# A change to a kernel

A Trainium2 kernel in raw Bass. Each change is traced through the code before it is run; then its result is given, and at the end why.

## The inputs

The reference program's inputs, by name, type and shape:

~~~text
x: float32 [8, 256, 256]
ctx_2048: float32 [8, 77, 512]
mask_BxS2_ik0: int32 [8, 77]
mask_BxS2_if0: int32 [8, 77]
L0_xattn_b: float32 [1]
L0_ffn_gate_w: float32 [256, 8]
L0_ffn_Wg: float32 [8, 256, 704]
L0_ffn_Wu: float32 [8, 256, 704]
L0_ffn_Wd: float32 [8, 704, 256]
L0_ffn_Sg: float32 [256, 352]
L0_ffn_Su: float32 [256, 352]
L0_ffn_Sd: float32 [352, 256]
L1_xattn_W_in: float32 [256, 256]
L1_xattn_b_in: float32 [256]
L1_xattn_g_res: float32 [256]
L1_xattn_g_init: float32 [512]
L1_ffn_gate_w: float32 [32, 256]
L1_ffn_e_bias: float32 [32]
L1_ffn_up_w: float32 [32, 128, 256]
L1_ffn_down_w: float32 [32, 256, 128]
L1_ffn_shared_up_w: float32 [512, 256]
L1_ffn_shared_down_w: float32 [256, 512]
~~~

## The kernel

This version passes the check below. Parts that the changes do not touch are left out, as marked.

~~~python
from contextlib import ExitStack
import numpy as np
import concourse.bass as bass
from concourse import mybir
F32 = mybir.dt.float32
BF16 = mybir.dt.bfloat16
I32 = mybir.dt.int32
U32 = mybir.dt.uint32
ALU = mybir.AluOpType
ACT = mybir.ActivationFunctionType
AX = mybir.AxisListType
P = 128
B, S, D = 8, 256, 256
NT = B * S // P
NG = NT // 4
GB = (0, 4, 8, 12, NT)
NR = len(GB) - 1
# ... lines 18 to 23 stand in the diff
WSH = 4 * IS0 + 3 * D
SC = 4
TOPK = 6
RW = 300
RW0, TRASH0 = D + 4, NBLK * P + P
RK, RC, RT6 = D, D + 8, D + 40
NB1 = (B * S * TOPK + E1 * (P - 1)) // P
TRASH = P * P + P
LOW = -3.0e38
EARLY = 12
LATE = NT - EARLY
EPS = 1e-5
RSQ_MAGIC = 1597463007.0
RSQ_SCALE = 64.0 / 9.0
CHAIN = 9
CI = 0
CL = CI + P
CT = CL + 77
CT2 = CT + 77
CIO = CT2 + 512
CTC = CIO + NBLK
CJ = CTC + 2
# ... lines 46 to 51 left out
def shape_constants():
    c = np.zeros((P, NC_ + RW), np.float32)
    c[:, CI:CI + P] = np.eye(P, dtype=np.float32)
    eps = np.float32(0.001)
    dt = -np.log(-np.expm1(-eps), dtype=np.float32)
    a = np.exp(-dt, dtype=np.float32)
    b = np.exp(-eps, dtype=np.float32)
    j = np.arange(KV)
    gap = j[None, :] - j[:, None]
    low = np.where(gap >= 0, np.float64(a) ** np.maximum(gap, 0), 0.0) * np.float64(b)
    c[:KV, CL:CL + KV] = np.where(low < 1e-37, 0.0, low)
    c[:KV, CT:CT + KV] = gap >= 0
    t = np.arange(S)
    for k in range(2):
        c[:, CT2 + k * S:CT2 + (k + 1) * S] = (np.arange(P)[:, None] + k * P) <= t[None, :]
        c[:, CTC + k] = np.arange(P) + k * P
    c[:, CIO:CIO + NBLK] = np.arange(NBLK)
    c[:, CJ] = np.arange(P)
    c[:, CTR:CTR + P] = np.arange(P)[:, None] < np.arange(P)[None, :]
    c[:, CIM:CIM + 16] = np.arange(16) * P
    e = np.arange(8)
    c[:, CLO:CLO + 64] = (e[None, :] < e[:, None]).reshape(-1)
    c[:, CT0:CT0 + NT] = (np.arange(NT)[None, :] * P + np.arange(P)[:, None]) * 2 + TRASH0
    c[:, CT6:CT6 + NT] = (np.arange(NT)[None, :] * P + np.arange(P)[:, None]) * TOPK + TRASH
    return c
class Queue:
    def __init__(self, sem):
        self.sem, self.count, self.items, self.met = sem, 0, [], {}
    def __call__(self, fn, *after, sig=True):
        for w in after:
# ... lines 82 to 84 left out
            if self.met.get(sem.name, 0) < value:
                self.met[sem.name] = value
                self.items.append((None, sem, value))
        self.items.append((fn, self.sem if sig else None, 1))
        if sig:
            self.count += 1
        return (self.sem, self.count)
    def wait(self, w):
        sem, value = w
        if self.met.get(sem.name, 0) < value:
            self.met[sem.name] = value
            self.items.append((None, sem, value))
    def dma(self, fn, sem, value, *after):
        self(fn, *after, sig=False)
        self.items[-1] = (fn, sem, 16)
        return (sem, value)
    def begin(self, n):
        self.number, self.outer, self.parts, self.ends = n, self.items, [], []
        self.at = self.count, dict(self.met)
    def part(self, skipped=0):
        self.count, self.met, self.items = self.at[0], dict(self.at[1]), []
        if skipped:
            self.wait((self.sem, self.count))
            self.items.append((lambda e: e.nop(), self.sem, skipped))
            self.count += skipped
    def keep(self, limit):
        self.parts.append((limit, self.items))
        self.ends.append((self.count, self.met))
    def join(self):
        self.items = self.outer + [(self.number, None, self.parts)]
        self.met = {k: min(m.get(k, 0) for c, m in self.ends) for k in self.ends[0][1]}
    def run(self, eng, items):
        for fn, sem, value in items:
# ... lines 118 to 125 left out
    def choose(self, eng, n, parts):
        limit, items = parts[0]
        if len(parts) == 1:
            self.run(eng, items)
            return
        with eng.If(n <= limit):
            self.run(eng, items)
        with eng.Else():
            self.choose(eng, n, parts[1:])
    def issue(self, eng):
        self.run(eng, self.items)
def build(nc, x, ctxt, mask, plT, b0, gate0, w0, w0s, winT, b_in, g_res, g_init, gate1, e_bias, w1, consts, out):
# ... lines 138 to 144 left out
    with ExitStack() as st:
        def alloc(st, name, shape, dt=F32):
            return st.enter_context(nc.sbuf_tensor(name, shape, dt))
        def sb(name, shape, dt=F32):
            return alloc(st, name, shape, dt)
        def sem(name):
            return st.enter_context(nc.semaphore(name))
        pe, act, dve, pool, sp = (Queue(sem("s_" + n)) for n in ("pe", "act", "dve", "pool", "sp"))
        X = sb("X", [P, NT, D])
        CC = sb("CC", [P, NC_])
# ... lines 155 to 171 left out
        XT = sb("XT", [P, 2, 2, P])
        XTR = sb("XTR", [P, 2, 2, P])
        M8 = sb("M8", [P, 8])
        RD = sb("RD", [P, 8])
        PR = sb("PR", [P, 2, NT])
        SLOT = sb("SLOT", [P, 2, NT], U32)
        TAB = sb("TAB", [1, NBLK + 1], I32)
        PB = st.enter_context(nc.psum_tensor("PB", [P, 8, 512], F32))
        s_x = [sem(f"s_x{i}") for i in range(NG)]
        s_in = {n: sem("s_in_" + n) for n in ("cc", "b0", "ctx0", "ctx1", "mask", "pl", "sm", "gi", "bin", "win", "ws", "w5", "w4", "dp")}
        s_w = [sem(f"s_w{i}") for i in range(4)]
        s_w1 = [sem(f"s_w1{i}") for i in range(5)]
        s_row = [sem(f"s_row{i}") for i in range(NR)]
        s_pad = sem("s_pad")
        s_xb = [sem(f"s_xb{i}") for i in range(6)]
        s_yb = [sem(f"s_yb{i}") for i in range(16)]
        s_y6 = [sem(f"s_y6{i}") for i in range(11)]
        s_xs = [sem(f"s_xs{i}") for i in range(3)]
        s_zero, s_spill, s_out = (sem(n) for n in ("s_zero", "s_spill", "s_out"))
        s_sc = [sem(f"s_sc{i}") for i in range(NG)]
        s_ga = [sem(f"s_ga{i}") for i in range(4)]
        ident = CC[:, CI:CI + P]
        one = ExitStack()
# ... lines 195 to 200 stand in the diff
        DPA = ROOM[0:KV + 1, 8320:10368].rearrange("k (b d) -> k b d", b=B)
        SELA = ROOM[0:KV + 1, 10368:12416]
        MB = ROOM[:, 12416:13032]
        SS = WK[:, 0:2 * NH * KV].rearrange("p (a h k) -> p a h k", a=2, h=NH)
        PT = WK[0:KV, 1232:2256]
        OT = WK[:, 2256:2512].rearrange("p (h d) -> p h d", h=NH)
        KB = WK[:, 2512:3744].rearrange("p (b c h k) -> p b c h k", b=2, c=2, h=4)
        VA = WK[0:KV, 3744:4272].rearrange("k (b h d) -> k b h d", b=2, h=NH)
        XN = WK[:, 4272:4784].rearrange("p (a d) -> p a d", a=2)
        MI = WK[:, 0:B * KV].bitcast(I32)
        XNA = BIG[:, 4, 0:NT * RW0].rearrange("p (t d) -> p t d", t=NT)
        PLT = WK[0:KV, 4784:4792]
        PLI = WK[0:KV, 4792:4800].bitcast(I32)
        GI = WK[0:KV, 4800:5056]
        def load(name, k, dst, src, q=sp, *after):
            return q.dma(lambda e: e.dma_start(dst, src), s_in[name], 16 * k, *after)
        t_x = [sp.dma(lambda e: e.dma_start(X[:, 0:4, :], xd[:, 0:4, :]), s_x[0], 16)] + [None] * (NG - 1)
        t_cc = load("cc", 1, CC[:], consts[:, 0:NC_])
        cxd = ctxt.rearrange("b k d -> k b d")
        t_mask = load("mask", 1, MI, mask.rearrange("b k -> (b k)").partition_broadcast(P), act)
        t_b0 = load("b0", 1, B0[:], b0.partition_broadcast(P))
        t_cx = [load("ctx0", 1, CX[:, 0:2, :], cxd[:, 0:2, :], act), load("ctx1", 1, CX[:, 2:B, :], cxd[:, 2:B, :], act)]
# ... lines 223 to 232 left out
        t_wsh = load("ws", 1, WS[:], w0s)
        t_w = [sp.dma(lambda e, j=j: e.dma_start(BIG[:, j, :], w0[j]), s_w[j], 16) for j in range(4)]
# ... lines 235 to 259 left out
        t_idb = dve(lambda e: e.tensor_copy(IDB[:], ident), t_cc)
# ... lines 261 to 282 left out
        def norm_steps(g, t, to, scale):
# ... lines 284 to 292 left out
            to[g] = t
# ... lines 294 to 322 left out
        def job_mark(k):
# ... lines 324 to 327 left out
            if k == 1:
                F["one"] = dve(lambda e: e.memset(SELA, 1.0))
        def job_cnt(q):
# ... lines 331 to 336 left out
            F["b7"] = dve(lambda e: e.tensor_scalar(s, PB[0:KV, 7, :], -1.0, 0.0, ALU.add, ALU.max), t, F["one"])
# ... lines 338 to 356 left out
        def job_dp(q):
# ... lines 358 to 360 left out
            F["b7"] = act(lambda e: e.activation(DPA[0:KV, 2 * q:2 * q + 2, :].rearrange("k b d -> k (b d)"),
                                                 PB[0:KV, 7, :], ACT.Copy), F[("dp", q)])
# ... lines 363 to 367 left out
        TK = [{} for _ in range(NT)]
        def tk(i, what):
            return TK[i].get(what) if 0 <= i < NT else None
        def att_keys(b):
# ... lines 372 to 374 left out
            for j in range(4):
                t2 = act(lambda e, j=j: e.activation(
                    KB[32 * j:32 * j + 32, b % 2, :, j, :],
                    PB[32 * j:32 * j + 32, 0, 0:160].rearrange("p (c k) -> p c k", c=2)[:, :, 0:KV], ACT.Copy),
                    t, t_kb0, tk(2 * b - 3, "L"))
            for i in (2 * b, 2 * b + 1):
                TK[i]["kb"] = F["kb"] = t2
        def att_values(b):
# ... lines 383 to 385 left out
            for i in (2 * b, 2 * b + 1):
                TK[i]["va"] = t3
        def att0(i):
            g = TK[i]
            g["xn"] = act(lambda e: e.activation(XN[:, i % 2, :], X[:, i, :], ACT.Identity, bias=BX[:, i:i + 1],
                                                 scale=R2[:, i:i + 1]), T_RS[i // 4], tk(i - 2, "tq"))
        def att1(i):
            g = TK[i]
            for c in range(2):
                g["tq"] = pe(lambda e, c=c: e.transpose(PB[:, 1, c * P:(c + 1) * P], XN[:, i % 2, c * P:(c + 1) * P],
                                                        ident), g["xn"], tk(i - 1, "xt"), F.get(("n2", 1)))
            g["xt"] = F["xt"] = act(lambda e: e.activation(XT[:, i % 2, :, :].rearrange("p c t -> p (c t)"), PB[:, 1, 0:D],
                                                 ACT.Copy), g["tq"], tk(i - 2, "L"))
            if i % 2 == 0:
                att_keys(i // 2)
        def att2(i):
            g, b = TK[i], i // 2
            for c in range(2):
                g["L"] = pe(lambda e, c=c: e.matmul(PB[:, 2 + c, 0:4 * KV], XT[:, i % 2, c, :],
                                                    KB[:, b % 2, c, :, :].rearrange("p h k -> p (h k)"),
                                                    start=True, stop=True),
                            g["xt"], g["kb"], tk(i - 1, "s1"))
# ... lines 408 to 418 left out
        def att2x(i):
            s = SS[:, i % 2, :, :]
            TK[i]["ex"] = act(lambda e: e.activation(s, s, ACT.Exp), TK[i]["s2"])
        def att3(i):
            g = TK[i]
            for h in range(NH):
                g["tp"] = pe(lambda e, h=h: e.transpose(PB[0:KV, 4 + h // 4, (h % 4) * P:(h % 4 + 1) * P],
                                                        SS[:, i % 2, h, :], ident), g["ex"], tk(i - 1, "pt"))
            g["pt"] = act(lambda e: e.activation(PT, PB[0:KV, 4:6, :].rearrange("p u c -> p (u c)"), ACT.Copy),
                          g["tp"], tk(i - 1, "pv"))
        def att4(i):
            g, b = TK[i], i // 2
            for h in range(NH):
                g["pv"] = pe(lambda e, h=h: e.matmul(PB[:, 6, h * 33:h * 33 + 33], PT[:, h * P:(h + 1) * P],
                                                     VA[:, b % 2, h, :], start=True, stop=True),
                             g["pt"], g["va"], tk(i - 1, "o1"))
# ... lines 435 to 444 left out
        def att5(i):
            TK[i]["st"] = stats(i, TK[i]["o2"])
# ... lines 447 to 454 left out
        def router2(i):
            g, k = N2[i], i % 2
            for c in range(2):
                t = pe(lambda e, c=c: e.transpose(PB[:, k, 256 + c * P:256 + (c + 1) * P],
                                                  XNA[:, i, c * P:(c + 1) * P], ident),
                       g["xn"], F["xt"] if k else F["kb"], n2(i - 2, "xt"))
            g["xt"] = F["n2", k] = act(lambda e: e.activation(XTR[:, k, :, :].rearrange("p c t -> p (c t)"),
                                                              PB[:, k, 256:512], ACT.Copy), t, n2(i - 2, "r"))
        def router3(i):
            for c in range(2):
                N2[i]["r"] = pe(lambda e, c=c: e.matmul(PB[:, 6, 264 + i * 8:264 + (i + 1) * 8], XTR[:, i % 2, c, :],
                                                        G0[:, c, :], start=(c == 0), stop=(c == 1)),
                                N2[i]["xt"], t_sm, F["o1"], Z.get("lg"))
        LG0 = WK[:, 0:128].rearrange("p (t e) -> p t e", t=NT)
        Z = {}
        def logits(lo, hi):
            if (lo, hi) not in Z:
                Z["lg"] = Z[lo, hi] = dve(lambda e: e.tensor_copy(
                    LG0[:, lo:hi, :], PB[:, 6, 264 + 8 * lo:264 + 8 * hi].rearrange("p (t e) -> p t e", e=8)),
                    N2[hi - 1]["r"])
            return Z[lo, hi]
# ... lines 476 to 485 left out
        for n in range(NT + 7):
# ... lines 487 to 512 left out
            if n % 4 == 3 and 4 <= n < NT + 4:
                behind.append(norm_steps(n // 4 - 1, TK[n - 4]["st"], T_R2, None))
# ... lines 515 to 522 left out
        t_att = TK[NT - 1]["st"]
        t_spill = [sp.dma(lambda e: e.dma_start(DS[0], DPA.rearrange("k b d -> k (b d)")), s_spill, 16, F["b7"], t_bin),
                   sp.dma(lambda e: e.dma_start(DS[1], SELA), s_spill, 32, F["sel"])][1]
        t_w.append(load("w5", 1, BIG[:, 5:8, :].rearrange("p e c -> p (e c)"),
                        w0[5:8].rearrange("e p c -> p e c"), sp, t_att, t_spill, t_zero, TK[NT - 1]["va"], F["mk"]))
# ... lines 528 to 545 left out
        def routing():
            for lo, hi in ((0, NT - 4), (NT - 4, NT)):
                t_lg = logits(lo, hi)
                for i in range(lo, hi):
                    t = dve(lambda e, i=i: e.max(m8[:, i, :], LG0[:, i, :]), t_lg)
                t_max = t
                for i in range(lo, hi):
# ... lines 553 to 570 left out
            Z["pr"] = dve(lambda e: e.scalar_tensor_tensor(XNA[:, :, D + 3], PR[:, 1, :], -1.0, XNA[:, :, D + 2],
# ... lines 572 to 578 left out
                                              NB_.unsqueeze(1).broadcast_to([P, 8, 8]),
                                              CC[:, CLO:CLO + 64].rearrange("p (e f) -> p e f", e=8), ALU.mult), t)
            t_bs = dve(lambda e: e.tensor_reduce(BS, T1[:, 0:64].rearrange("p (e f) -> p e f", e=8), AX.X, ALU.add), t)
            t = dve(lambda e: e.tensor_scalar(BB, BS, float(P), None, ALU.mult), t_bs)
            t = dve(lambda e: e.tensor_tensor(TT, PRE, BB.unsqueeze(1).broadcast_to([P, NT, 8]), ALU.add), t)
            for k, a in enumerate((A1, A2)):
                t = dve(lambda e, a=a: e.tensor_tensor(a, a, TT, ALU.mult), t)
                t = dve(lambda e, a=a, k=k: e.tensor_reduce(SF[:, k, :], a, AX.X, ALU.add), t)
            dve(lambda e: e.tensor_copy(XNA[:, :, D], SF[:, 0, :]), t)
            dve(lambda e: e.tensor_copy(XNA[:, :, D + 1], CC[:, CT0:CT0 + NT]))
            t_slot = dve(lambda e: e.tensor_copy(SLOT[:], SF), t)
            for i in range(NT):
                for k in range(2):
                    pool.dma(lambda e, i=i, k=k: e.indirect_dma_start(
                        out=DX, out_offset=bass.IndirectOffsetOnAxis(ap=SLOT[:, k, i:i + 1], axis=0),
                        in_=XNA[:, i, :], in_offset=None), s_sc[i // 4],
                        16 * (2 * (i % 4) + k + 1), t_slot, t_zero)
            yield
            t = dve(lambda e: e.tensor_tensor(T2, CC[0:1, CIO:CIO + NBLK].unsqueeze(2).broadcast_to([1, NBLK, 8]),
                                              BS[0:1, :].unsqueeze(1).broadcast_to([1, NBLK, 8]), ALU.is_ge), t_bs)
            t = dve(lambda e: e.tensor_reduce(TF[:, 0:NBLK], T2[:, :, 1:8], AX.X, ALU.add), t)
            t = dve(lambda e: e.tensor_tensor(TF[:, NBLK:NBLK + 1], BS[0:1, 7:8], NB_[0:1, 7:8], ALU.add), t)
# ... lines 601 to 615 stand in the diff
        BLOCKS = (35, 36, 37, 38, NBLK)
        SPLIT = EARLY + BLOCKS[0] - 3
        R = [dict() for _ in items]
        def r(n, what):
            return R[n].get(what) if 0 <= n < len(R) else None
        def fetch(n):
            kind, i = items[n]
            if kind == "b":
                R[n]["x"] = sp.dma(lambda e: e.dma_start(XS[:, i % 3, :], DX[i * P:(i + 1) * P, :]), s_xs[i % 3],
                                   16 * (i // 3 + 1), *t_sc, *((r(n - 3, "tx"), r(n - 3, "to")) if i >= 3 else ()), Z["tab"])
            if kind == "s" and i >= EARLY:
                R[n]["x"] = dve(lambda e: e.tensor_scalar(XLATE[:, i % 2, :], X[:, i, :], MV[:, i, 0:1], RS[:, i:i + 1],
                                                          ALU.subtract, ALU.mult), r(n - 2, "tx"), F["hp"])
        def turn_x(n):
            kind, i = items[n]
            src = XS[:, i % 3, :] if kind == "b" else XNA[:, i, :] if i < EARLY else XLATE[:, i % 2, :]
            for c in range(2):
                R[n]["tx"] = pe(lambda e, c=c: e.transpose(PB[:, 6, c * P:(c + 1) * P], src[:, c * P:(c + 1) * P],
                                                           ident), r(n, "x"), r(n - 1, "xt"), Z["lg"])
            R[n]["xt"] = act(lambda e: e.activation(XT[:, n % 2, :, :].rearrange("p c t -> p (c t)"), PB[:, 6, 0:D],
                                                    ACT.Copy), R[n]["tx"], r(n - 2, "up1"))
        def target(n):
            kind, i = items[n]
            if kind == "b":
                t = dve(lambda e: e.tensor_scalar(DT[:, i % 4, 0:1], XS[:, i % 3, D:D + 1], float(-i * P),
                                                  CC[:, CJ:CJ + 1], ALU.add, ALU.not_equal), R[n]["x"])
                R[n]["w"] = dve(lambda e: e.tensor_scalar(DT[:, i % 4, 2:3], XS[:, i % 3, D + 3:D + 4], DT[:, i % 4, 0:1],
                                                          XS[:, i % 3, D + 2:D + 3], ALU.mult, ALU.add), t)
                t1 = dve(lambda e: e.tensor_scalar(DT[:, i % 4, 1:2], CC[:, CJ:CJ + 1], float(i * P),
# ... lines 645 to 650 stand in the diff
                if i == 0:
                    for t in (*t_w, Z["tab"]):
# ... lines 653 to 694 stand in the diff
                def wsl(a, b):
                    return BIG[:, bass.ds(regs[i], 1), a:b].rearrange("p e c -> p (e c)")
                base, nch = 4 * I0, 6
            else:
                def wsl(a, b):
# ... lines 700 to 710 stand in the diff
                R[n]["y"] = dve(lambda e: e.tensor_scalar(YS[:, i % 2, :], PB[:, 7, 0:D], DT[:, i % 4, 2:3], None, ALU.mult),
                                R[n]["dn"], r(n - 2, "ys"), Z["pr"], R[n]["w"])
                R[n]["ys"] = pool.dma(lambda e: e.indirect_dma_start(
# ... lines 714 to 720 stand in the diff
            if n + 3 <= LB:
# ... lines 722 to 732 stand in the diff
                    a, b = w4_cuts[p], w4_cuts[p + 1]
                    t = load("w4", p + 1, BIG[:, 4, a:b], w0[4][:, a:b], sp, t_sc[p], R[n + 1]["tx"])
                if n + 2 == EARLY:
                    t_w.append(t)
            if n < N:
                up(n)
        def clear_rows(k):
            sp.dma(lambda e: e.dma_start(
                DX1[1 + 4 * P * k:1 + 4 * P * (k + 1), :].rearrange("(n p) d -> p n d", p=P),
                consts[:, NC_:NC_ + RW].unsqueeze(1).broadcast_to([P, 4, RW])), s_pad, 16 * (k + 1))
        t_clear = (s_pad, 16 * 32)
        steps0 = routing()
        next(steps0)
        turn_x(0)
        next(steps0)
        def blocks(lo, hi):
            for n in range(lo, hi):
                block_iteration(n)
                if n >= 1:
                    down(n - 1)
                next(steps0, None)
                if 0 <= n - EARLY - 2 < 32:
                    clear_rows(n - EARLY - 2)
        queues = pe, act, dve, pool, sp
        def read_number(q, ap, t):
            def load_(e):
                n_of[q] = e.value_load(ap, min_val=0, max_val=P)
            q(load_, t, sig=False)
# ... lines 761 to 765 left out
        for q_ in queues:
            read_number(q_, TAB[0:1, NBLK:NBLK + 1], Z["tab"])
        one.close()
# ... lines 769 to 788 left out
        YB = (WS[:, 0:2048].rearrange("p (a d) -> p a d", a=8), GY[:].rearrange("p a k d -> p (a k) d"))
# ... lines 790 to 810 left out
        H3, BK = {}, {}
# ... lines 812 to 822 left out
        def turned(i, src):
            b = bank(i)
            for c in range(2):
                t = pe(lambda e, c=c: e.transpose(PB[:, b, c * P:(c + 1) * P], src[:, c * P:(c + 1) * P], ident),
                       H3[("q", i)], *BK.get(b, ()))
            H3[("tq", i % 4)] = t
            return b, t
        def combine(g):
            a, b = GB[g], GB[g + 1]
            for lo, hi in ((a, a + 2), (a + 2, b)) if g == 0 else ((a, b),):
                t = None
                for k in range(2):
                    t = dve(lambda e, k=k, lo=lo, hi=hi: e.tensor_tensor(
                        X[:, lo:hi, :], X[:, lo:hi, :], GY[:, lo % 4:lo % 4 + hi - lo, k, :], ALU.add), t,
                        *[H3[("y", i)] for i in range(lo, hi)])
                    yield 0
                for i in range(lo, hi):
# ... lines 840 to 842 left out
                for i in range(lo, hi):
# ... lines 844 to 847 left out
        def attend(g):
# ... lines 849 to 860 left out
            def turn(i):
                k, t = turned(i, XQ[:, i % 4, :])
                H3[("x", i)] = act(lambda e: e.activation(XP(i).rearrange("p c t -> p (c t)"), PB[:, k, 0:D], ACT.Copy),
                                   t, H3.get(("m", i - 4)))
                BK[k] = (H3[("x", i)],)
            def mul(i):
                o, k = PB[:, bank(i), D:2 * D], bank(i)
                for c in range(2):
                    pe(lambda e, c=c: e.matmul(o, XP(i)[:, c, :], WIN[:, c, :], start=(c == 0), stop=False),
                       H3[("x", i)], H3["win"], *BK[k])
# ... lines 871 to 874 left out
                BK[k] = (t,)
# ... lines 876 to 887 left out
        def prep(g):
# ... lines 889 to 899 left out
            def turn(i):
                k, t = turned(i, XR[:, i, 0:D])
                H3[("xt", i)] = act(lambda e: e.activation(XTA[:, :, i * P:(i + 1) * P],
                                                           PB[:, k, 0:D].rearrange("p (c t) -> p c t", c=2), ACT.Copy), t)
                BK[k] = (H3[("xt", i)],)
            def rout(i):
                k = bank(i)
                for c in range(2):
                    t = pe(lambda e, c=c: e.matmul(PB[:, k, 256:288], XTA[:, c, i * P:(i + 1) * P], G1[:, c, :],
                                                   start=(c == 0), stop=(c == 1)), H3[("xt", i)], t_sm, *BK[k])
                H3[("r", g)] = act(lambda e: e.activation(SC_[:, g % 2, i - a, :], PB[:, k, 256:288], ACT.Sigmoid), t,
                                   H3.get(("comb", g - 2)))
                BK[k] = (H3[("r", g)],)
# ... lines 913 to 947 left out
        def route(g):
# ... lines 949 to 1027 left out
            for k, (s_, d_) in enumerate(((0, 1), (1, 2), (2, 1), (1, 2), (2, 1))):
# ... lines 1029 to 1047 left out
            for i in range(a, b):
                for j in range(TOPK):
                    pool.dma(lambda e, i=i, j=j: e.indirect_dma_start(
                        out=DX1, out_offset=bass.IndirectOffsetOnAxis(ap=SLOT1[:, i, j:j + 1], axis=0),
# ... lines 1052 to 1063 left out
            op(lambda e: e.scalar_tensor_tensor(EV[:, 0:1], upto[:, 31:32], float(P), EV[:, 0:1], ALU.mult, ALU.add))
            H3["base"] = op(lambda e: e.tensor_tensor(EV[:, 1:2], EV[:, 1:2], upto[:, 31:32], ALU.add), t)
            yield 1
        def slot(*gens):
            live = [x for x in gens if x is not None]
            while live:
                for x in list(live):
                    if next(x, 1):
                        live.remove(x)
        for q_ in queues:
            q_.begin(lambda q_=q_: n_of[q_])
        state = list(items), [dict(x_) for x_ in R], list(bn), dict(regs), list(unloaded)
        for n_blocks in BLOCKS:
            items[:] = state[0][:EARLY + n_blocks] + state[0][EARLY + NBLK:]
            R[:] = [dict(x_) for x_ in state[1][:EARLY + n_blocks]] + [dict() for _ in range(LATE)]
            bn[:], unloaded[:] = state[2], state[4]
            LB, N = EARLY + n_blocks - 1, len(items)
            for q_ in queues:
                q_.part((NBLK - n_blocks) * per_block[q_])
            blocks(SPLIT, LB + 2)
            t_ys = [R[LB]["ys"], R[LB - 1]["ys"], R[LB]["y"]]
            for q_ in (act, dve, pool, sp):
# ... lines 1086 to 1092 stand in the diff
            load("dp", 1, R16[0:KV + 1, 0:2048], DS[0], sp)
            load("dp", 2, SELT, DS[1], sp)
            t_dp = (s_in["dp"], 32)
            t_w1s = sp.dma(lambda e: e.dma_start(W1S[:], w1[0:SC].rearrange("c p n -> p c n")), s_w1[4], 16)
            steps = combine(0)
            for n in range(LB + 2, N):
                block_iteration(n)
                if n == LB + 2:
                    down(n - 1)
                    for k in range(2):
                        H3["win"] = dve(lambda e, k=k: e.tensor_scalar(WIN[:, k, :], WIN[:, k, :], GR[:, k:k + 1], None,
                                                                       ALU.mult), t_win, t_sm)
                    route_init()
                elif n < N - 1:
                    slot(steps)
                    down(n - 1)
                    whole(steps)
                    steps = attend(0)
                else:
                    act(lambda e: e.activation(RD[:, 0:1], CC[:, CJ:CJ + 1], ACT.Sigmoid), t_cc, t_att)
                    for k in range(CHAIN):
                        next(steps)
                    down(n - 1)
            block_iteration(N)
            for k in range(GB[1]):
                next(steps)
            down(N - 1)
            last1 = (R[N - 1]["dn"], R[N - 1]["y"])
            for q_ in (act, dve, pool):
                for t in last1:
                    q_.wait(t)
            for q_ in queues:
                q_.keep(n_blocks)
        for q_ in queues:
            q_.join()
        t_ys = ()
        route_pads()
        whole(steps)
        def begin(g, rest):
            a, b = GB[g], GB[g + 1]
            own, ahead = prep(g), None
            for k in range(CHAIN + b - a):
                next(own)
                next(rest, None)
            whole(rest)
            if g + 1 < NR:
                whole(combine(g + 1))
                ahead = attend(g + 1)
                for k in range(CHAIN):
                    next(ahead)
            whole(own)
            if g + 1 < NR:
                for k in range(GB[g + 2] - b + 1):
# ... lines 1146 to 1152 stand in the diff
        drained = [None] * NR
        group_of = {i: g for g in range(NR) for i in range(GB[g], GB[g + 1])}
        def up1(n):
            c, g = units[n]
            lo, hi = GB[g] * P, GB[g + 1] * P
            b, q, o = n % 2, rec[n], rec[n - 2] if n >= 2 else {}
            for k in range(2):
                q["up"] = pe(lambda e, k=k: e.matmul(PB[:, b, 0:hi - lo], W1S[:, c, k * P:(k + 1) * P],
                                                     XTA[:, k, lo:hi], start=(k == 0), stop=(k == 1)),
                             t_w1s, H3[("xt", GB[g + 1] - 1)], o.get("sg"))
            q["sg"] = act(lambda e: e.activation(SG[:, b, 0:hi - lo], PB[:, b, 0:hi - lo], ACT.Relu), q["up"], o.get("h"))
            q["h"] = act(lambda e: e.activation(HF[:, b, 0:hi - lo], SG[:, b, 0:hi - lo], ACT.Square), q["sg"], o.get("dn"))
        def down1(n):
            c, g = units[n]
            a, m = GB[g], GB[g + 1] - GB[g]
            b, q = n % 2, rec[n]
            for t4 in range(m):
                q["dn"] = pe(lambda e, t4=t4: e.matmul(
                    PB[:, 6 + t4 // 2, (t4 % 2) * D:(t4 % 2 + 1) * D],
                    HF[:, b, t4 * P:(t4 + 1) * P], W1S[:, c, 256:512],
                    start=(c == 0 and t4 % 2 == 0), stop=False, skip_group_check=True),
                    q["h"], drained[g - 1] if g and c == 0 else None)
            if c == SC - 1:
                for t4 in range(m):
                    t = pe(lambda e, t4=t4: e.matmul(PB[:, 6 + t4 // 2, (t4 % 2) * D:(t4 % 2 + 1) * D], ident,
                                                     X[:, a + t4, :], start=False, stop=True, skip_group_check=True),
                           H3[("s", g)])
                drained[g] = act(lambda e: e.activation(
                    X[:, a:a + m, :], PB[:, 6:8, :].rearrange("p a (t d) -> p (a t) d", t=2)[:, 0:m, :], ACT.Copy), t)
# ... lines 1182 to 1184 left out
        for g in range(NR):
# ... lines 1186 to 1188 left out
            up1(u)
# ... lines 1190 to 1200 left out
            up1(u + 1)
            up1(u + 2)
# ... lines 1203 to 1206 left out
        for n in range(first, len(units) + 1):
            if n < len(units):
                up1(n)
            if n > first:
                down1(n - 1)
            if n == first:
                t = dve(lambda e: e.tensor_scalar(D2, ident, EV[:, 4:5], None, ALU.mult), H3["base"])
                t = pe(lambda e: e.matmul(PB[:, 4, 0:P], ONF, D2, start=True, stop=True), t, H3["ones"], *BK[4])
# ... lines 1215 to 1236 left out
        def turn1(s):
            for j in range(2):
                for k in range(2):
                    G[s]["T"] = pe(lambda e, j=j, k=k: e.transpose(
                        PB[:, s % 2, (2 * j + k) * P:(2 * j + k + 1) * P], XB[:, (2 * s + j) % 12, k * P:(k + 1) * P],
                        ident), XL_[2 * s + j], pr(s - 2, "xt"), rec[-2 + s % 2]["sg"])
            G[s]["xt"] = act(lambda e: e.activation(XTB[:, s % 3, :, :, :].rearrange("p a k t -> p (a k t)"),
                                                    PB[:, s % 2, :], ACT.Copy), G[s]["T"], pr(s - 3, "U"))
# ... lines 1245 to 1256 left out
        def four_experts(queue, q):
            def load_(e):
                packed[queue, q] = e.value_load(TABE[0:1, q:q + 1], min_val=0, max_val=E1 ** 4 - 1)
            queue(load_, t_tabe, *(t_w1e if q == 0 else ()), sig=False)
        def expert(queue, b):
            return (packed[queue, b // 4] >> (5 * (b % 4))) & (E1 - 1)
        def w1e(b, lo, hi):
            return W1E[:, bass.ds(expert(pe, b), 1), lo:hi].rearrange("p e c -> p (e c)")
        def weights2(s):
            for j in range(2):
                G[s]["w", j] = dve(lambda e, j=j: e.tensor_copy(
                    WUP[:, s % 2, j, :], W1E[:, bass.ds(expert(dve, 2 * s + j), 1), 0:256].rearrange("p e c -> p (e c)")),
                    pr(s - 2, "U"))
        def up2(s):
            for j in range(2):
                for k in range(2):
                    G[s]["U"] = pe(lambda e, j=j, k=k: e.matmul(
                        PB[:, 4 + s % 4, j * P:(j + 1) * P], WUP[:, s % 2, j, k * P:(k + 1) * P], XTB[:, s % 3, j, k, :],
                        start=(k == 0), stop=(k == 1)), G[s]["xt"], G[s]["w", j], pr(s - 4, "h"), H3["base"], t_meta,
                        drained[NR - 1] if s % 4 > 1 else None)
        def square2(s):
            u = PB[:, 4 + s % 4, 0:256]
            ht = HT1[:, s % 3, :, :].rearrange("p b c -> p (b c)")
            G[s]["sg"] = act(lambda e: e.activation(ht, u, ACT.Relu), G[s]["U"], pr(s - 3, "D"))
            G[s]["h"] = dve(lambda e: e.tensor_tensor(ht, ht, u, ALU.mult), G[s]["sg"])
        def down2(s):
            for j in range(2):
                b = 2 * s + j
                G[s]["D"] = pe(lambda e, b=b, j=j: e.matmul(PB[:, 2 + s % 2, j * D:(j + 1) * D], HT1[:, s % 3, j, :],
                                                            w1e(b, 256, 512), start=True, stop=True),
                               G[s]["h"], pr(s - 2, "y"), *BK[2], *BK[3])
            for j in range(2):
                b = 2 * s + j
                G[s]["y"] = act(lambda e, b=b, j=j: e.activation(
                    YB[b // 8 % 2][:, b % 8, :], PB[:, 2 + s % 2, j * D:(j + 1) * D], ACT.Copy, scale=WT[:, b:b + 1]),
                    G[s]["D"], YT.get(b - 16), MQ[s // 2], H3[("g", NT - 1)])
            for b in (2 * s, 2 * s + 1):
                YT[b] = pool.dma(lambda e, b=b: e.indirect_dma_start(
                    out=DY1, out_offset=bass.IndirectOffsetOnAxis(ap=DST[:, b:b + 1], axis=0),
# ... lines 1296 to 1303 left out
        def fetch6(i):
            pages = 6 * GB[group_of[i] + 1] + 31
            last6[("l", i)] = sp.dma(
                lambda e: e.dma_start(Y6[place(i)], y6d[i]), s_y6[place(i)], 16 * (i // 5 + 1 if i < 10 else 1),
                last6.get(i - 5) if i < 10 else G[last_pair[0]]["D"], rec[-1]["up"],
# ... lines 1309 to 1319 left out
        def sum_pe(i):
            bank_ = i // 2
            o = PB[:, bank_, 0:D]
            for k in range(TOPK):
                last6[i] = pe(lambda e, k=k: e.matmul(o, ident, Y6[place(i)][:, k * D:(k + 1) * D], start=(k == 0),
                                                      stop=False), last6[("l", i)], *free_after)
            t = pe(lambda e: e.matmul(o, ident, X[:, i, :], start=False, stop=True), drained[NR - 1])
            ends[i] = act(lambda e: e.activation(X[:, i, :], o, ACT.Copy), t)
# ... lines 1328 to 1366 left out
        def finish_with(n_pairs, fetched):
            for s in range(COMMON, n_pairs + 2):
                fetched = step(s, n_pairs, fetched)
            free_after.extend(G[n_pairs - j][k] for j in (1, 2, 3, 4) for k in ("xt", "y", "h"))
# ... lines 1371 to 1387 left out
        before = [[dict(x_) for x_ in G]] + [dict(d) for d in shared_state[1:]]
        for n_pairs in PAIRS:
            for d, old in zip(shared_state[1:], before[1:]):
                d.clear()
                d.update(old)
            for d, old in zip(G, before[0]):
                d.clear()
                d.update(old)
# ... lines 1396 to 1399 left out
            for q_ in queues:
                q_.keep(2 * n_pairs)
        for q_ in queues:
            q_.join()
        with nc.Block() as block:
            @block.tensor
            def _(e):
                pe.issue(e)
            @block.vector
            def _(e):
                dve.issue(e)
            @block.scalar
            def _(e):
                act.issue(e)
            @block.gpsimd
            def _(e):
                pool.issue(e)
            @block.sync
            def _(e):
                sp.issue(e)
                e.wait_ge(s_out, 8 * NT)
def rows(a):
# ... lines 1422 to 1429 stand in the diff
    return np.concatenate(w, 2), np.concatenate(ws, 1)
def chunks_l1(i):
    u = np.concatenate([np.asarray(i["L1_ffn_shared_up_w"]), np.asarray(i["L1_ffn_up_w"]).reshape(E1 * P, D)], 0)
    d = np.concatenate([np.asarray(i["L1_ffn_shared_down_w"]).T,
                        np.asarray(i["L1_ffn_down_w"]).transpose(0, 2, 1).reshape(E1 * P, D)], 0)
    u = u.T.reshape(2, P, SC + E1, P).transpose(2, 1, 0, 3).reshape(SC + E1, P, 2 * P)
    return np.ascontiguousarray(np.concatenate([u, d.reshape(SC + E1, P, D)], 2))
def kernel(**inputs):
    import concourse.bacc as _bacc
    from concourse import mybir as _mybir
    from concourse.bass_utils import run_bass_kernel_spmd as _run
    i = {k: np.asarray(v) for k, v in inputs.items()}
    def split_rows(a):
        return np.ascontiguousarray(a.reshape(2, P, -1).transpose(1, 0, 2))
    given = {
        "x": i["x"], "ctxt": i["ctx_2048"], "mask": i["mask_BxS2_ik0"],
        "plT": np.ascontiguousarray(i["mask_BxS2_if0"].T), "b0": i["L0_xattn_b"],
        "gate0": split_rows(i["L0_ffn_gate_w"]), "w0": weights_l0(i)[0], "w0s": weights_l0(i)[1],
        "winT": split_rows(np.ascontiguousarray(i["L1_xattn_W_in"].T)), "b_in": i["L1_xattn_b_in"],
        "g_res": np.ascontiguousarray(i["L1_xattn_g_res"].reshape(2, P).T), "g_init": i["L1_xattn_g_init"],
        "gate1": split_rows(np.ascontiguousarray(i["L1_ffn_gate_w"].T)), "e_bias": i["L1_ffn_e_bias"],
# ... lines 1451 to 1454 left out
    for name, a in given.items():
        a = np.ascontiguousarray(a)
        arrays[f"in_{name}"] = a
        args.append(nc.dram_tensor(f"in_{name}", a.shape, _mybir.dt.from_np(a.dtype), kind="ExternalInput").ap())
    args.append(nc.dram_tensor("out_x", (B, S, D), _mybir.dt.float32, kind="ExternalOutput").ap())
# ... lines 1460 to 1462 left out
~~~

## The check

Each version is built for the chip and then run in the instruction-level simulator with its race detector on. The run must end, and the outputs must be finite and agree with the reference within bounds. A version can fail by a data race, a semaphore race, a deadlock, NaN or inf, wrong values, a read of memory that it has not written, or a refusal by the build. The simulator fills memory that was never written with NaN and refuses most reads of bytes that still belong to an earlier tile. The race detector takes semaphore waits and drains, with what follows from them, as order. Queue order serves between TensorE's matmuls and transposes, except in the row-tile case below; on another engine it does not order a compute instruction's write after an earlier compute instruction's read, whatever the distance. It also counts as data races, when nothing orders them, two engines on one PSUM bank and 32-partition quadrant, reads included; two matmuls from different row tiles of one tiling mode into one bank and quadrant; and two Pool instructions in which different Q7 cores both read or both write the same 16 partitions, the cores being counted from each operand's start partition. A wait on an engine's compute instruction covers its earlier compute instructions. Most reads of SBUF or PSUM bytes last written under another tensor's name are refused, padding included.

## Change 1, to the kernel above

~~~diff
--- before.py
+++ after.py
@@ -18,6 +18,7 @@
 KV = 77
 NH, DH = 8, 32
 E0, I0, IS0 = 8, 704, 352
+IR = 64
 E1 = 32
 NBLK = NT * 2 + E0 - 1
 WE = 4 * I0 + 6 * D
@@ -195,6 +196,7 @@
         WS = sb("WS", [P, WSH])
         WK = sb("WK", [P, 5152])
         BIG = alloc(one, "BIG", [P, E0, WE])
+        UPW = [[alloc(one, f"UPW{m}{k}", [P, 2, (6 - m) * P]) for k in range(m + 1)] for m in range(2)]
         ROOM = BIG[:, 5:8, :].rearrange("p e c -> p (e c)")
         CX = ROOM[0:KV, 0:4096].rearrange("k (b d) -> k b d", b=B)
         A = ROOM[:, 4096:8320]
@@ -601,15 +603,13 @@
             Z["tab"] = dve(lambda e: e.tensor_copy(TAB[:], TF), t)
         t_sc = [(s_sc[q], 16 * 8) for q in range(NG)]
         XS = WK[:, 1536:1536 + 3 * RW0].rearrange("p (a d) -> p a d", a=3)
-        SGB = WK[:, 2316:2316 + 704]
+        SGB = WK[:, 512:512 + 768]
         HB = WK[:, 3020:3020 + 1536].rearrange("p (a c) -> p a c", a=2)
         XLATE = WK[:, 4556:5068].rearrange("p (a d) -> p a d", a=2)
         DEST = WK[:, 5068:5068 + NBLK].bitcast(U32)
         DT = WK[:, 5108:5120].rearrange("p (a k) -> p a k", a=4)
         YS = WK[:, 0:512].rearrange("p (a d) -> p a d", a=2)
-        HTB = WK[:, 512:512 + 768]
-        for lo, hi in ((352, 384), (704, 768)):
-            t_h0 = pool(lambda e, lo=lo, hi=hi: e.memset(HB[:, :, lo:hi], 0.0), t_att, TK[NT - 1]["va"])
+        t_h0 = pool(lambda e: e.memset(HB[0:IR, :, 5 * P:6 * P], 0.0), t_att, TK[NT - 1]["va"])
         items = ([("s", i) for i in range(EARLY)] + [("b", i) for i in range(NBLK)]
                  + [("s", i) for i in range(EARLY, NT)])
         LB = EARLY + NBLK - 1
@@ -645,6 +645,18 @@
                                                    XS[:, i % 3, D + 1:D + 2], ALU.add, ALU.max))
                 R[n]["to"] = dve(lambda e: e.tensor_tensor(DEST[:, i:i + 1], DT[:, i % 4, 0:1], DT[:, i % 4, 1:2],
                                                            ALU.add), t, t1)
+        def weights(n, m):
+            kind, i = items[n] if n < len(items) else ("s", 0)
+            if kind == "b":
+                if m == 1:
+                    for t in t_w if i == 0 else ():
+                        dve.wait(t)
+                    dve(lambda e: copy_regs.__setitem__(i, e.value_load(TAB[0:1, i:i + 1], min_val=0, max_val=E0 - 1)),
+                        Z["tab"], sig=False)
+                lo, hi = ((0, 6 * P), (6 * P, 11 * P))[m]
+                R[n]["wc%d" % m] = dve(lambda e: e.tensor_copy(
+                    UPW[m][n % (m + 1)][:], BIG[:, bass.ds(copy_regs[i], 1), 0:4 * I0].rearrange(
+                        "p e (k c) -> p (e k) c", k=2)[:, :, lo:hi]), r(n - m - 1, "up%d" % m))
         def up(n):
             kind, i = items[n]
             if kind == "b":
@@ -653,42 +665,41 @@
                         pe.wait(t)
                 pe(lambda e: regs.__setitem__(i, e.value_load(TAB[0:1, i:i + 1], min_val=0, max_val=E0 - 1)),
                    Z["tab"], sig=False)
-                def wsl(a, b):
-                    return BIG[:, bass.ds(regs[i], 1), a:b].rearrange("p e c -> p (e c)")
-                width, halves = I0, 2
+                o = PB[:, 3 * (n % 2):3 * (n % 2) + 3, :].rearrange("p b c -> p (b c)")
+                free = r(n - 2, "h")
+                for m in range(2):
+                    for c in range(6 - m):
+                        to = (c + 5 * m if c < 5 else 10) * P
+                        for k in range(2):
+                            R[n]["up%d" % m] = pe(lambda e, m=m, c=c, k=k, to=to: e.matmul(
+                                o[:, to:to + P], UPW[m][n % (m + 1)][:, k, c * P:(c + 1) * P], XT[:, n % 2, k, :],
+                                start=(k == 0), stop=(k == 1)), R[n]["xt"], R[n]["wc%d" % m], free)
+                weights(n + 1, 0)
+                act(lambda e: e.activation(SGB[:, 0:5 * P], o[:, 0:5 * P], ACT.Silu), R[n]["up0"], r(n - 1, "h"))
+                R[n]["sg"] = act(lambda e: e.activation(SGB[P - IR:P, 5 * P:6 * P], o[0:IR, 10 * P:11 * P], ACT.Silu))
+                dve(lambda e: e.tensor_tensor(HB[P - IR:P, n % 2, 5 * P:6 * P], SGB[P - IR:P, 5 * P:6 * P],
+                                              o[P - IR:P, 10 * P:11 * P], ALU.mult), R[n]["sg"], r(n - 2, "dn"), t_h0)
+                R[n]["h"] = dve(lambda e: e.tensor_tensor(HB[:, n % 2, 0:5 * P], SGB[:, 0:5 * P], o[:, 5 * P:10 * P],
+                                                          ALU.mult), R[n]["up1"])
             else:
-                def wsl(a, b):
-                    return WS[:, a:b]
-                width, halves = IS0, 1
-            for m in range(2):
-                for h in range(halves):
-                    for k in range(2):
-                        a = (2 * m + k) * width + h * 352
-                        R[n]["up%d" % m] = pe(lambda e, m=m, h=h, k=k, a=a: e.matmul(
-                            PB[:, 2 * m + h, 0:352], XT[:, n % 2, k, :], wsl(a, a + 352),
-                            start=(k == 0), stop=(k == 1)),
-                            R[n]["xt"], t_wsh, r(n - 1, "sg") if m == 0 else r(n - 1, "h"))
-            w = slice(0, halves)
-            R[n]["sg"] = act(lambda e: e.activation(SGB[:, 0:352 * halves].rearrange("p (a c) -> p a c", a=halves),
-                                                    PB[:, w, 0:352], ACT.Silu), R[n]["up0"], r(n - 1, "h"))
-            R[n]["h"] = dve(lambda e: e.tensor_tensor(
-                HB[:, n % 2, 0:352 * halves].rearrange("p (a c) -> p a c", a=halves),
-                SGB[:, 0:352 * halves].rearrange("p (a c) -> p a c", a=halves),
-                PB[:, 2:2 + halves, 0:352], ALU.mult), R[n]["sg"], R[n]["up1"], r(n - 2, "th"), t_h0)
-        def turn_h(n):
-            kind, i = items[n]
-            nch = 6 if kind == "b" else 3
-            for j in range(nch):
-                m = 96 if n > LB and j == 2 else P
-                R[n]["th"] = pe(lambda e, j=j, m=m: e.transpose(PB[0:m, 4 + j // 4, (j % 4) * P:(j % 4 + 1) * P],
-                                                                HB[:, n % 2, j * P:j * P + m], ident),
-                                R[n]["h"], r(n - 1, "hta"), r(n - 1, "htb"))
-            w = min(nch, 4) * P
-            R[n]["hta"] = act(lambda e: e.activation(HTB[:, 0:w], PB[:, 4, 0:w], ACT.Copy), R[n]["th"],
-                              r(n - 1, "dn"))
-            if nch > 4:
-                R[n]["htb"] = dve(lambda e: e.tensor_copy(HTB[:, 512:768], PB[:, 5, 0:256]), R[n]["th"],
-                                  r(n - 1, "dn"))
+                late = n > LB
+                bg, bu = (0, 2) if late else (3 * (n % 2), 3 * (n % 2) + 1)
+                for m, b in enumerate((bg, bu)):
+                    for c in range(3):
+                        w = min(P, IS0 - c * P)
+                        for k in range(2):
+                            a = (2 * m + k) * IS0 + c * P
+                            R[n]["up%d" % m] = pe(lambda e, k=k, a=a, w=w, b=b, c=c: e.matmul(
+                                PB[0:w, b, c * P:(c + 1) * P], WS[:, a:a + w], XT[:, n % 2, k, :],
+                                start=(k == 0), stop=(k == 1)), R[n]["xt"], t_wsh, r(n - 1 if late else n - 2, "h"))
+                w = IS0 - 2 * P
+                weights(n + 1, 0)
+                act(lambda e: e.activation(SGB[:, 0:2 * P], PB[:, bg, 0:2 * P], ACT.Silu), R[n]["up0"], r(n - 1, "h"))
+                R[n]["sg"] = act(lambda e: e.activation(SGB[0:w, 2 * P:3 * P], PB[0:w, bg, 2 * P:3 * P], ACT.Silu))
+                dve(lambda e: e.tensor_tensor(HB[:, n % 2, 0:2 * P], SGB[:, 0:2 * P], PB[:, bu, 0:2 * P], ALU.mult),
+                    R[n]["sg"], R[n]["up1"], r(n - 2, "dn"))
+                R[n]["h"] = dve(lambda e: e.tensor_tensor(HB[0:w, n % 2, 2 * P:3 * P], SGB[0:w, 2 * P:3 * P],
+                                                          PB[0:w, bu, 2 * P:3 * P], ALU.mult))
         def down(n):
             kind, i = items[n]
             if kind == "b":
@@ -700,11 +711,11 @@
                     return WS[:, a:b]
                 base, nch = 4 * IS0, 3
             for j in range(nch):
-                m = 96 if n > LB and j == 2 else P
-                R[n]["dn"] = pe(lambda e, j=j, m=m: e.matmul(PB[:, 7, 0:D], HTB[0:m, j * P:(j + 1) * P],
+                m = IS0 - 2 * P if kind == "s" and j == 2 else P
+                R[n]["dn"] = pe(lambda e, j=j, m=m: e.matmul(PB[:, 7, 0:D], HB[0:m, n % 2, j * P:(j + 1) * P],
                                                         wsl(base + j * D, base + (j + 1) * D)[0:m, :],
                                                         start=(j == 0), stop=(j == nch - 1)),
-                                R[n]["hta"], r(n, "htb"), r(n - 1, "y"))
+                                R[n]["h"], r(n - 1, "y"))
             if kind == "s":
                 R[n]["y"] = dve(lambda e: e.tensor_tensor(X[:, i, :], X[:, i, :], PB[:, 7, 0:D], ALU.add), R[n]["dn"])
             else:
@@ -714,7 +725,7 @@
                     out=DY, out_offset=bass.IndirectOffsetOnAxis(ap=DEST[:, i:i + 1], axis=0),
                     in_=YS[:, i % 2, :], in_offset=None), s_y2[i % 2], 16 * (i // 2 + 1), R[n]["y"], R[n]["to"])
         s_y2 = [sem(f"s_y{i}") for i in range(2)]
-        regs = {}
+        regs, copy_regs = {}, {}
         N = len(items)
         w4_cuts = (0, 4 * RW0, 8 * RW0, 12 * RW0, WE)
         def block_iteration(n):
@@ -722,11 +733,10 @@
                 fetch(n + 3)
             if LB < n + 2 < N:
                 fetch(n + 2)
-            if n >= 1:
-                turn_h(n - 1)
             if n + 1 < N:
                 turn_x(n + 1)
                 target(n + 1)
+                weights(n + 1, 1)
             if n + 1 < EARLY and ((n + 1) % 4 == 3 or n + 2 == EARLY):
                 q = (n + 1) // 4
                 for p in range(q, NG if n + 2 == EARLY else q + 1):
@@ -1086,7 +1096,7 @@
                 q_.wait(R[LB]["dn"])
             H3.clear()
             BK.clear()
-            BK.update({1: (R[LB]["sg"],), 3: (R[LB]["h"],)})
+            BK.update({1: (R[LB]["h"],), 3: (R[LB]["h"],)})
             t_win = load("win", 1, WIN[:], winT, sp)
             for i in range(4):
                 gather(i)
@@ -1146,7 +1156,7 @@
                     next(ahead)
             return ahead
         ahead = begin(0, iter(()))
-        for t in (R[N - 1]["sg"], R[N - 1]["h"], R[N - 1]["hta"], R[N - 1]["xt"], R[N - 1]["y"], *BK[1], *BK[3]):
+        for t in (R[N - 1]["sg"], R[N - 1]["h"], R[N - 1]["xt"], R[N - 1]["y"], *BK[1], *BK[3]):
             pe.wait(t)
         units = [(c, g) for g in range(NR) for c in range(SC)]
         rec = [dict() for _ in units]
@@ -1422,8 +1432,10 @@
     return np.moveaxis(a.reshape(*a.shape[:-2], 2, P, a.shape[-1]), -3, -2).reshape(*a.shape[:-2], P, -1)
 def weights_l0(i):
     d = np.asarray(i["L0_ffn_Wd"])
-    d = np.concatenate([d, np.zeros((E0, 6 * P - I0, D), np.float32)], 1).reshape(E0, 6, P, D)
-    w = [rows(np.asarray(i["L0_ffn_Wg"])), rows(np.asarray(i["L0_ffn_Wu"])), d.transpose(0, 2, 1, 3).reshape(E0, P, -1)]
+    d = np.concatenate([d[:, 0:5 * P], np.zeros((E0, P - IR, D), np.float32), d[:, 5 * P:]], 1).reshape(E0, 6, P, D)
+    g, u = (np.asarray(i["L0_ffn_W" + n]) for n in "gu")
+    w = [rows(np.concatenate([g, u[..., 5 * P:], u[..., 0:5 * P]], -1)),
+         d.transpose(0, 2, 1, 3).reshape(E0, P, -1)]
     s = np.asarray(i["L0_ffn_Sd"])
     s = np.concatenate([s, np.zeros((3 * P - IS0, D), np.float32)], 0).reshape(3, P, D).transpose(1, 0, 2)
     ws = [rows(np.asarray(i["L0_ffn_Sg"])), rows(np.asarray(i["L0_ffn_Su"])), s.reshape(P, -1)]
~~~

### Trace

**Step 1. The hunks in order.**
- `IR = 64`, the last partial chunk of I0 = 704.
- `UPW`: one [P,2,768] and two [P,2,640] F32 tensors on stack `one`.
- `SGB` moves to WK 512:1280. `HTB` goes. The memset `t_h0` is now HB[0:64, :, 640:768].
- `weights(n, m)`: a DVE register load and DVE copies from BIG into UPW.
- `up`: weights become stationary. Block items use banks 0-2 or 3-5 by parity. Early shared items use 3*(n%2) and the next bank; late ones use 0 and 2. `turn_h` goes.
- `down`: reads HB directly and waits on `h`.
- `copy_regs` is new. `weights(n + 1, 1)` goes into `block_iteration`.
- `BK` bank 1 now waits on `h`. The `hta` wait goes.
- Host packing of w0 puts the up tail next to the gate tail, with zero rows in Wd.

**Step 2. Host layout against the copies.** `rows` gives [P, k, 1408] with k outermost, which is 2816 = 4*I0 columns. Within one k, columns 0:640 are gate, 640:704 the gate tail, 704:768 the up tail and 768:1408 up 0:640. The copy splits `(k c)` with c = 1408 and takes 0:768 for m=0 and 768:1408 for m=1. Those are the UPW shapes. Chunk 5 of m=0 therefore gives the gate tail on partitions 0:64 and the up tail on 64:128. WE stays 4*I0 + 6*D = 4352, so `base` holds.

**Step 3. The tail through to Wd.** ACT reads o[0:64, 1280:1408] and writes SGB[64:128, 640:768]. DVE multiplies SGB[64:128] by o[64:128, 1280:1408] into HB[64:128, n%2, 640:768]. All of its operands start at partition 64, and only one comes from PSUM. Wd chunk 5 has zero rows 0:64 and real rows 64:128. HB[0:64] there is set by `t_h0`, and the DVE instruction waits on that. Shared items write only HB columns 0:384, so the zeros survive. Values agree.

**Step 4. Space.** UPW adds 6144 + 2*5120 = 16384 bytes per partition. The printed tensors are:
- BIG 8*4352*4 = 139264
- UPW 16384
- WK 20608
- WS 8704
- X 16384
- CC, at least 4304
- XT and XTR 4096
- M8, RD, PR, SLOT and TAB, about 480

They sum to about 210224. The Trainium skill, on the SBUF page, gives about 208 KiB usable, so about 2,600 remain. B0 takes perhaps 4 of that. The other allocations are in left-out lines 155 to 171, so no total can be formed. A refusal is possible but not shown.

**Step 5. UPW reuse.** wc0(13) is issued in up(12) and waits on `r(12,"up0")`, the last reader of the single m=0 buffer; that token is already set, because `weights(n + 1, 0)` follows the PE loops. wc1(14) waits on `r(12,"up1")`, the last user of slot 0. PE waits on `wc0` and `wc1` before its reads. Each buffer is guarded both ways.

**Step 6. Is `copy_regs[0]` set, and are all weights loaded, at the first copy?** weights(12,1) is called in block_iteration(11), before weights(12,0) inside up(11). It waits on every member of `t_w`. The w4 load is appended at n = 10, where n+2 == EARLY, so it is included. At the branch, SPLIT = 44: weights(44,1) was issued in iteration 43 and weights(45,1) in iteration 44. The register load always precedes its use. At n+1 > LB the kind is "s" and nothing is issued.

**Step 7. HB and SGB.** HB slot n%2 is rewritten after `r(n-2,"dn")`, and `down` waits on `h`, DVE's last write of the item. SGB is rewritten by ACT after `r(n-1,"h")`. Any earlier routing temporaries at WK 512:1280 are in left-out lines.

**Step 8. Can PE overwrite a previous item's banks?** For block n = 12, `o` is banks 0-2 and `free` is h(10). For n = 13 it is banks 3-5 and h(11). h(n) follows sg(n) through DVE's wait, so it covers ACT's reads as well. Late shared items use banks 0 and 2 and wait on h(n-1). At n = LB+1 that covers the block before, so this reuse is ordered.

**Step 9. Within one item, do ACT and PE share a bank?** Take n = 12, with `o` over banks 0, 1 and 2. The m=0 matmuls write columns 0:640 and 1280:1408, so bank 0, the first 128 columns of bank 1, and columns 256:384 of bank 2. The m=1 matmuls write `to` = 640, 768, 896, 1024 and 1152. The first three fall in bank 1 (512:1024) and the last two in bank 2.

The first Silu reads `o[:, 0:5 * P]`, columns 0:640, so it reads bank 1 at 512:640. Its waits are `R[n]["up0"], r(n - 1, "h")`. `up0` is the count after the twelfth matmul; the ten m=1 matmuls come after it. The second Silu reads bank 2 at 1280:1408 with no further wait.

**Step 10. Does anything else order these two?** The m=1 matmuls wait on `R[n]["xt"]`, `wc1` and `free`. For n = 12, `xt` is ACT's copy of the transposed x, issued before this Silu. wc1(12) is a DVE copy issued in iteration 11, and `free` is h(10). None of them follows Silu(12). In the other direction, ACT waits on h(11), which follows only up1(11). The copy wc0(13) waits on up0(12) and is not a wait of either side. So PE writes bank 1, columns 640:1024, while ACT may read bank 1 in the same four quadrants; the same holds in bank 2, quadrants 0 and 1. With odd n the pair is banks 4 and 5.

The Trainium skill's PSUM page says that a different address in the same bank and quadrant still collides, reads included. The removed code kept gate in banks 0-1 and up in 2-3, so its early Silu touched no bank of up1. The new shared path also keeps `bg` and `bu` apart. Only the block path packs gate chunk 4 and the tail into up's banks.

**Step 11. Accumulation flags in the packed banks.** Each 128-column group does k=0 with start and k=1 at once, before another start in that bank. Finished data survives a clear of bits. No wrong sum arises.

**Step 12. Weighing.** The unordered pair of step 10 exists for every block item on every schedule. Nothing printed orders it, and the check counts it as a data race. A space refusal rests on unseen lines and ranks below it. The forecast is a PSUM bank conflict between ACT's `SGB[:, 0:5 * P]` Silu and PE's m=1 matmuls, first at n = 12.

Verdict before the run: it fails with a data race (chance of passing: 5 in 100).

### Result

The version failed with a data race.

~~~text
PsumBankConflict: PSUM bank conflict (core 0): Activation READ(PB) and the earlier PE WRITE(PB) both use PSUM bank 1, partitions 0-31, and nothing orders them: the earlier instruction is PE instruction #668 and engine Activation is only synchronized with PE instructions through #662.
Prior Instruction I-901 :  PE Matmult out=[dt.float32@PB_set+896:[[4096, 128], [1, 128]]] in=[dt.float32@XT_set+128:[[512, 128], [1, 128]], dt.float32@UPW10_set+896:[[1280, 128], [1, 128]]] start_tensor_calc=False stop_tensor_calc=True tile_size=(128, 128) tile_position=(0, 0)  update:S[s_pe]++1
Current Instruction I-17599 : ACT Activation wait:S[s_dve]>=392 out=[dt.float32@WK_set+512:[[5152, 128], [1, 640]]] in=[dt.float32@PB_set:[[4096, 128], [1, 640]], 0, 1, 0] func=ActivationFunctionType.Silu  update:S[s_act]++1
~~~

## Trying a fix

Steps 9 and 10 found this. PE #662 is `up0`; #668 is the m=1, c=2, k=1 matmul at PB column 896, bank 1. Activation's Silu waits only through #662. It must wait on `up1`, which covers both Silus and keeps the bank packing.

~~~diff
--- before.py
+++ after.py
@@ -676,5 +676,5 @@
                                 start=(k == 0), stop=(k == 1)), R[n]["xt"], R[n]["wc%d" % m], free)
                 weights(n + 1, 0)
-                act(lambda e: e.activation(SGB[:, 0:5 * P], o[:, 0:5 * P], ACT.Silu), R[n]["up0"], r(n - 1, "h"))
+                act(lambda e: e.activation(SGB[:, 0:5 * P], o[:, 0:5 * P], ACT.Silu), R[n]["up1"], r(n - 1, "h"))
                 R[n]["sg"] = act(lambda e: e.activation(SGB[P - IR:P, 5 * P:6 * P], o[0:IR, 10 * P:11 * P], ACT.Silu))
                 dve(lambda e: e.tensor_tensor(HB[P - IR:P, n % 2, 5 * P:6 * P], SGB[P - IR:P, 5 * P:6 * P],
~~~

`up1` is PE's last up matmul of the item, so both Silus start after every write to its three banks, and the next item uses the other three. The matmuls need only earlier ACT and DVE work, so no cycle arises. No count or space changes. A fault behind this one remains possible: routing temporaries near the moved `SGB`, or the skipped counts of the branches, rest on left-out lines. Passing is likely. Chance of passing: 78 in 100.

The patched version passed the check.

The run confirms that with `R[n]["up1"]` as its wait the block path passes; the patched version was not run on a chip. The patch cures the fault: both Silus, and the DVE tail multiply through `sg`, now follow the m=1 matmuls. It gives up ACT's overlap with those matmuls. "the next item uses the other three" fails at LB+1 when LB is even: banks 0 and 2 are then reused, after a wait on the `h` of item LB. "need only earlier ACT and DVE work" omits PE's `t_w` waits.

## Why change 1 failed

The check's text and the Trainium skill's PSUM page order two engines by bank and quadrant, not by address. Before the change gate had banks 0-1 and up banks 2-3, so a Silu that waited on `up0` alone was safe. A chip would be harmed where the two accesses overlap in time: the page gives `PSUM_COLLISION`, with readers mostly getting wrong data (not run here).

The trace in hindsight. The forecast was right. Steps 9 and 10 decided it, and they hold. Recounted: 12 m=0 and 10 m=1 matmuls, 16384 bytes of UPW, 210224 bytes in the printed sum. Step 10 left out the DVE tail multiply, which reads bank 2 after `sg` and was exposed in the same way. Step 4 rested on left-out allocations; the build went through, so the space doubt is settled. Step 7's question about routing temporaries in WK also rested on left-out lines; the patched version keeps that `SGB` range and passes.

To carry over. When matmul outputs are repacked densely across PSUM banks and an early reader waits on only the first part of them, list the banks each part writes and each reader touches, and check that no later matmul shares a bank and quadrant with a reader it is not ordered against.
